# A change to a kernel

A Trainium2 kernel in raw Bass. Each change is traced through the code before it is run; then its result is given, and at the end why.

## The inputs

The reference program's inputs, by name, type and shape:

~~~text
x: float32 [4, 256, 128]
ctx_1024: float32 [4, 256, 128]
g_xattn: float32 [1]
g_ffn: float32 [1]
L0_ffn_router_w: float32 [8, 128]
L0_ffn_actor_w1: float32 [50, 128]
L0_ffn_actor_b1: float32 [50]
L0_ffn_actor_w2: float32 [6, 50]
L0_ffn_actor_b2: float32 [6]
L0_ffn_gate_w: float32 [8, 336, 128]
L0_ffn_up_w: float32 [8, 336, 128]
L0_ffn_down_w: float32 [8, 128, 336]
~~~

## The kernel

This version passes the check below. Parts that the changes do not touch are left out, as marked.

~~~python
from contextlib import ExitStack
import concourse.bass as bass
from concourse import mybir
BATCH, ROWS, DIM = 4, 256, 128
EXPERTS, INNER, MAX_K, ACTOR = 8, 336, 6, 50
P = 128
TILES = BATCH * ROWS // P
HALVES = ROWS // P
LANE_COLS = 16
LANES = ROWS // LANE_COLS
QUAD = 32
LAG = 2
GROUP = 8
RING = 4 * GROUP
STEPS = 288
GROUPS = STEPS // GROUP
TURNS = STEPS // RING
BLOCK = 8
BLOCKS = ROWS // BLOCK
CHUNK_ENDS = [96, 192, 240, 256]
SKEW = LAG * (LANES - 1)
D_WIDTH = ROWS + 2 * SKEW + 4
M_PAD = 32
M_WIDTH = STEPS + M_PAD + 8
SUB = 112
SUBS = INNER // SUB
# ... lines 27 to 34 stand in the diff
          const32, const16, dist_dram, mask_dram, out):
    F32, F16, F32R = mybir.dt.float32, mybir.dt.float16, mybir.dt.float32r
    ALU, ACT, AX = mybir.AluOpType, mybir.ActivationFunctionType, mybir.AxisListType
    with ExitStack() as stack:
        def sb(name, shape, dtype=F32):
            return stack.enter_context(nc.sbuf_tensor(name, shape, dtype))
# ... lines 41 to 50 stand in the diff
        mv = sb("mv", [P, TILES, 2])
        var = sb("var", [P, TILES])
        std = sb("std", [P, TILES])
# ... lines 54 to 75 stand in the diff
        Dk = sb("Dk", [P, LANE_COLS, STEPS])
        Dring = sb("Dring", [P, RING, LANE_COLS])
        ring = sb("ring", [P, RING, LANE_COLS + 1])
# ... lines 79 to 89 stand in the diff
        upsum = sb("upsum", [P, BLOCK, ROWS], F16)
        lab = sb("lab", [P, 2, ROWS + 1], F16)
# ... lines 92 to 94 left out
        junk = sb("junk", [P, ROWS])
        entry0 = sb("entry0", [P, 1])
# ... lines 97 to 108 stand in the diff
        tile1 = [sb(f"tile1_{i}", [P, TILES]) for i in range(6)]
        pair = sb("pair", [P, TILES, EXPERTS, EXPERTS])
        pair2 = sb("pair2", [P, TILES, EXPERTS, EXPERTS])
# ... lines 112 to 123 stand in the diff
        cleared = sem("cleared")
        ring_clear = sem("ring_clear")
# ... lines 126 to 131 stand in the diff
        masks_stored = sem("masks_stored")
        dring_ready = sem("dring_ready")
        sweep = sem("sweep")
        diff_ready = sem("diff_ready")
        signs_ready = sem("signs_ready")
        masks_moved = sem("masks_moved")
# ... lines 138 to 141 left out
        entry_psum, path_ready, attn_psum, x1_ready = map(sem, ("entry_psum", "path_ready", "attn_psum", "x1_ready"))
        var2_ready, std2_ready, xn2_ready = map(sem, ("var2_ready", "std2_ready", "xn2_ready"))
        xT_psum, xT_ready, xT_hi_ready, xT_lo_ready = map(sem, ("xT_psum", "xT_ready", "xT_hi_ready", "xT_lo_ready"))
        router_psum, actor_psum, actor_ready, choice_psum = map(sem, ("router_psum", "actor_psum", "actor_ready", "choice_psum"))
# ... lines 146 to 152 stand in the diff
        ident16 = c16[:, H_IDENT:H_IDENT + P]
        def half16(t, at):
            return t[:, at:at + ROWS]
        units = [(h, e) for h in range(HALVES) for e in range(EXPERTS)]
        @block.sync
        def _(sp):
            sp.dma_start(x[:], x_tok).then_inc(x_in, 16)
            sp.dma_start(c32[:], const32).then_inc(c32_in, 16)
            sp.dma_start(gin[:], gates).then_inc(gates_in, 16)
            for h in range(HALVES):
                sp.wait_ge(dist_ready, BATCH * (h + 1))
# ... lines 164 to 175 stand in the diff
                upto = groups * GROUP + 1
                sp.wait_ge(signs_ready, 2 * groups)
                for b in range(BATCH):
                    dst = bass.AP(mask_dram.tensor, b * 2 * ROWS * M_WIDTH + sent + M_PAD - 1,
# ... lines 180 to 190 left out
            sp.wait_ge(labels_ready, 1)
            for b in range(BATCH):
# ... lines 193 to 205 stand in the diff
                pool.wait_ge(sweep, 3 * GROUP * (group + 1))
                if not head or q_ >= 2:
                    pool.wait_ge(signs_ready, group * 2 - 2)
                left = ring[:, s:s + GROUP, 0:LANE_COLS]
                nc.gpsimd.tensor_tensor(out=diff[:, q_ % 2, 0], in0=left, in1=mring[:, s:s + GROUP, :],
                                        op=ALU.subtract).then_inc(diff_ready, 1)
                nc.gpsimd.tensor_tensor(out=diff[:, q_ % 2, 1], in0=left, in1=ring[:, s:s + GROUP, 1:LANE_COLS + 1],
# ... lines 213 to 218 stand in the diff
                pool.wait_ge(w_hi_ready, k * 2)
                nc.gpsimd.tensor_tensor(out=gu_lo[:, bass.ds(k - 1, 1)], in0=gu_w[:, bass.ds(k - 1, 1)],
# ... lines 221 to 227 left out
            nc.gpsimd.tensor_tensor(out=upsum[:], in0=upsum[:],
                                    in1=half16(c16, H_TWICE2).unsqueeze(1).to_broadcast([P, BLOCK, ROWS]),
                                    op=ALU.add).then_inc(upsum_ready, 1)
# ... lines 231 to 257 stand in the diff
            def dist_group(slot, group_start):
                nc.scalar.activation(Dring[:, slot * GROUP:(slot + 1) * GROUP, :].rearrange("p t j -> p j t"),
                                     Dk[:, :, group_start], ACT.Copy).then_inc(dring_ready, 1)
            def sign_group(half, own, after):
# ... lines 262 to 271 stand in the diff
                    sc.wait_ge(sweep, k * (12 * GROUP) + 3 * GROUP * (s + 1))
# ... lines 273 to 280 stand in the diff
            for pr in range(BLOCK // 2):
                sc.wait_ge(masks_psum, 2 * (pr + 1))
                src = bank[4 + pr][:].bitcast(F16)[:, 0:2 * ROWS].rearrange("p (r j) -> p r j", r=2)
# ... lines 284 to 291 left out
            def silu_tile(v):
                sc.wait_ge(gu_psum, v + 1)
                if v >= 2:
                    sc.wait_ge(act_ready, v - 1)
                nc.scalar.activation(silu[:, v % 2, :], bank[v % 2][0:SUB, :], ACT.Silu).then_inc(silu_ready, 1)
# ... lines 297 to 318 stand in the diff
            def link(ins):
                steps[0] += 1
                ins.then_inc(dve_step, 1)
                dve.wait_ge(dve_step, steps[0])
            def norm(src, own, dst, var_sem, std_sem, out_sem):
# ... lines 324 to 334 left out
                for n in range(TILES):
                    nc.vector.tensor_scalar(dst[:, n, :], src[:, n, :], mv[:, n, 0:1], rstd[:, n:n + 1],
                                            ALU.subtract, ALU.mult).then_inc(out_sem, 1)
            nc.vector.memset(ring[:], FAR).then_inc(ring_clear, 1)
# ... lines 339 to 356 stand in the diff
                before = (u - 1) % RING
                if u % GROUP == GROUP - 1 and (not head or u == RING - 1):
# ... lines 359 to 416 left out
            for r in range(BLOCK - 1, -1, -1):
# ... lines 418 to 423 left out
                                                    scalar=0.0, op0=ALU.mult, op1=ALU.max, accum_out=q[:, r:r + 1]))
                nc.vector.scalar_tensor_tensor(out=path[:, r, :], in0=half16(c16, H_TWICE4), scalar=q[:, r:r + 1],
# ... lines 426 to 435 stand in the diff
                nc.vector.tensor_copy(xT[:, h * 512:(h + 1) * 512], bank[6 + h][:]).then_inc(xT_ready, 1)
                dve.wait_ge(xT_ready, h + 1)
                dve.wait_ge(xT_hi_ready, h + 1)
                nc.vector.tensor_tensor(out=xT_lo[:, h * 512:(h + 1) * 512], in0=xT[:, h * 512:(h + 1) * 512],
                                        in1=xT_hi[:, h * 512:(h + 1) * 512].bitcast(F32), op=ALU.subtract)\
# ... lines 441 to 448 stand in the diff
                nc.vector.tensor_tensor(out=shifted[:], in0=logit[:], in1=wide(top[:], EXPERTS), op=ALU.subtract)\
                    .then_inc(shifted_ready, 1)
                mine = logit[:].unsqueeze(3).to_broadcast([P, TILES, EXPERTS, EXPERTS])
                others = logit[:].unsqueeze(2).to_broadcast([P, TILES, EXPERTS, EXPERTS])
                earlier = c32[:, C_EARLIER:C_EARLIER + 64].rearrange("p (e o) -> p e o", e=EXPERTS)
                link(nc.vector.tensor_tensor(out=pair[:], in0=others, in1=mine, op=ALU.is_equal))
                link(nc.vector.tensor_tensor(out=pair[:], in0=pair[:],
                                             in1=earlier.unsqueeze(1).to_broadcast([P, TILES, EXPERTS, EXPERTS]),
                                             op=ALU.mult))
# ... lines 458 to 463 stand in the diff
                link(nc.vector.tensor_reduce(out=best[:], in_=choice[:], axis=AX.X, op=ALU.max))
                link(nc.vector.tensor_tensor(out=first[:], in0=choice[:], in1=wide(best[:], MAX_K), op=ALU.is_equal))
                order = c32[:, C_ORDER:C_ORDER + MAX_K].unsqueeze(1).to_broadcast([P, TILES, MAX_K])
                link(nc.vector.tensor_tensor(out=first[:], in0=first[:], in1=order, op=ALU.mult))
# ... lines 468 to 478 stand in the diff
                    dve.wait_ge(act_hi_ready, v - 1)
                    dve.wait_ge(act_lo_ready, v - 1)
                nc.vector.tensor_tensor(out=act[:, v % 2, :], in0=silu[:, v % 2, :], in1=bank[2 + v % 2][0:SUB, :],
                                        op=ALU.mult).then_inc(act_ready, 1)
            def low_part(v):
# ... lines 484 to 531 stand in the diff
            pe.wait_ge(xnT_ready, 2)
            for r in range(BLOCK):
                for plane in range(2):
                    for h in range(HALVES):
                        at = (r % 2) * ROWS + h * P
                        src = KT[:, h, plane].rearrange("p b (k r) -> p (b k) r", r=BLOCK)[:, :, r]
                        last = nc.tensor.transpose(bank[plane * 4 + r // 2][:].bitcast(F16)[:, at:at + P], src, ident16)
                last.then_inc(masks_psum, 1)
            pe.wait_ge(entries_ready, BLOCKS - 1)
# ... lines 541 to 555 stand in the diff
                last = nc.tensor.transpose(bank[6 + n // 4][:, (n % 4) * P:(n % 4 + 1) * P], xn[:, n, :], ident)
                if n % 4 == 3:
                    last.then_inc(xT_psum, 1)
            def split_mm(dst, w_hi, w_lo, a_hi, a_lo, start, stop):
                mm(dst, w_hi, a_hi, start=start, stop=False)
                mm(dst, w_hi, a_lo, start=False, stop=False)
                return mm(dst, w_lo, a_hi, start=False, stop=stop)
            def gate_up(v):
                h, e = units[v // SUBS]
                m = v % SUBS
                if v % (SUBS * EXPERTS) == 0:
                    pe.wait_ge(xT_lo_ready, h + 1)
                    pe.wait_ge(xT_hi_ready, h + 1)
                if v >= 2:
                    pe.wait_ge(act_ready, v - 1)
                tok = slice(h * 512, (h + 1) * 512)
                for part in range(2):
                    col = slice(m * SUB, (m + 1) * SUB)
# ... lines 574 to 619 stand in the diff
    p = np.arange(P)
    c32[p, C_IDENT + p] = 1
    c32[p, C_DIAG + p % BLOCKS] = 1
    c32[p // BLOCKS, C_BATCH + p] = 1
# ... lines 624 to 629 stand in the diff
    j = np.arange(ROWS)
# ... lines 631 to 633 left out
def kernel(x, ctx_1024, g_xattn, g_ffn, L0_ffn_router_w, L0_ffn_actor_w1, L0_ffn_actor_b1, L0_ffn_actor_w2,
# ... lines 635 to 639 left out
    c32, c16 = constants()
# ... lines 641 to 660 left out
    dist_dram = nc.dram_tensor("dist_dram", (BATCH * ROWS, D_WIDTH), mybir.dt.float32, kind="Internal").ap()
    mask_dram = nc.dram_tensor("mask_dram", (BATCH, ROWS, 2, M_WIDTH), mybir.dt.float16, kind="Internal").ap()
# ... lines 663 to 666 left out
~~~

## The check

Each version is built for the chip and then run in the instruction-level simulator with its race detector on. The run must end, and the outputs must be finite and agree with the reference within bounds. A version can fail by a data race, a semaphore race, a deadlock, NaN or inf, wrong values, a read of memory that it has not written, or a refusal by the build. The simulator fills memory that was never written with NaN and refuses most reads of bytes that still belong to an earlier tile.

## Change 1, to the kernel above

~~~diff
--- before.py
+++ after.py
@@ -27,8 +27,20 @@
 HALF_TOKENS = BATCH * P
 FAR = 1e30
 LABEL = 1.0 / 1024
-C_IDENT, C_DIAG, C_BATCH, C_EARLIER, C_ORDER, C_FIRST = 0, 128, 160, 288, 352, 360
-C_WIDTH = 361
+ACTOR_PAD = 64
+UNITS = HALVES * EXPERTS
+V_TOTAL = UNITS * SUBS
+V_SCORES = 4
+def v_wide(u):
+    return max(SUBS * u + 3, V_SCORES + 1)
+def v_scale(u):
+    return SUBS * u + 6
+def v_turn(h):
+    return v_scale((h + 1) * EXPERTS - 1) + (2 if h < HALVES - 1 else 0)
+def adds(u):
+    return u - u // EXPERTS
+C_IDENT, C_DIAG, C_BATCH, C_EARLIER, C_ORDER, C_FIRST, C_MINE, C_PICK = 0, 128, 160, 288, 352, 360, 361, 365
+C_WIDTH = 373
 H_IDENT, H_LABEL, H_TWICE, H_TWICE2, H_TWICE4 = 0, 128, 384, 640, 896
 H_WIDTH = 1152
 def build(nc, x_tok, ctx_t, ctx_blk, gates, w_gate, w_up, w_down, w_router, w_a1, b_a1, w_a2, b_a2,
@@ -41,10 +53,10 @@
         def sem(name):
             return stack.enter_context(nc.semaphore(name))
         x = sb("x", [P, TILES, DIM])
-        ctxb = sb("ctxb", [P, BLOCK, DIM])
         c32 = sb("c32", [P, C_WIDTH])
         c16 = sb("c16", [P, H_WIDTH], F16)
         ones = sb("ones", [P, P])
+        warm_in, warm_w = sb("warm_in", [P, 512], F16), sb("warm_w", [P, P], F16)
         gin = sb("gin", [1, 2])
         tg = sb("tg", [P, 2])
         stats = sb("stats", [P, TILES, 6])
@@ -54,22 +66,33 @@
         rstd = sb("rstd", [P, TILES])
         xn = sb("xn", [P, TILES, DIM])
         bb = sb("bb", [P, TILES])
-        KT = sb("KT", [P, HALVES, 2, BATCH, ROWS], F16)
         entry = sb("entry", [BATCH, BLOCKS])
         gu_hi = sb("gu_hi", [P, EXPERTS, 2, INNER], F32R)
+        dn_hi = sb("dn_hi", [SUB, EXPERTS, SUBS * DIM], F32R)
+        with nc.sbuf_tensor("gu_w", [P, EXPERTS, 2, INNER], F32) as gu_w, \
+                nc.sbuf_tensor("dn_w", [SUB, EXPERTS, SUBS * DIM], F32) as dn_w:
+            pass
         gu_lo = sb("gu_lo", [P, EXPERTS, 2, INNER], F32R)
-        dn_hi = sb("dn_hi", [SUB, EXPERTS, SUBS * DIM], F32R)
         dn_lo = sb("dn_lo", [SUB, EXPERTS, SUBS * DIM], F32R)
         wr = sb("wr", [P, EXPERTS])
         wa1 = sb("wa1", [P, ACTOR])
         ba1 = sb("ba1", [ACTOR, 1])
-        wa2 = sb("wa2", [ACTOR, MAX_K])
-        ba2 = sb("ba2", [1, MAX_K])
+        wa2 = sb("wa2", [ACTOR + 1, MAX_K])
+        pick = sb("pick", [2 * EXPERTS, EXPERTS, P], F32R)
+        alignment = ExitStack()
+        def sb(name, shape, dtype=F32):
+            return alignment.enter_context(nc.sbuf_tensor(name, shape, dtype))
+        KT = sb("KT", [P, HALVES, 2, BATCH, ROWS], F16)
+        ctxb = sb("ctxb", [P, BLOCK, DIM])
+        ctx_part = sb("ctx_part", [P, BLOCK, DIM], F32R)
+        ctx_hi = sb("ctx_hi", [P, BLOCK, BATCH, DIM], F32R)
+        ctx_lo = sb("ctx_lo", [P, BLOCK, BATCH, DIM], F32R)
         early = ExitStack()
         def sb(name, shape, dtype=F32):
             return early.enter_context(nc.sbuf_tensor(name, shape, dtype))
         ctxT = sb("ctxT", [P, BATCH * ROWS])
         ctxsq = sb("ctxsq", [P, BATCH * ROWS])
+        ctxsum = sb("ctxsum", [P, BATCH * ROWS])
         sq_junk = sb("sq_junk", [P, DIM])
         xnT = sb("xnT", [P, TILES * P])
         DT = sb("DT", [P, TILES, D_WIDTH])
@@ -79,11 +102,9 @@
         mring = sb("mring", [P, RING, LANE_COLS])
         diff = sb("diff", [P, 2, 2, GROUP, LANE_COLS])
         K = sb("K", [P, LANE_COLS, 2, STEPS + 2], F16)
-        gu_w = sb("gu_w", [P, EXPERTS, 2, INNER])
-        dn_w = sb("dn_w", [SUB, EXPERTS, SUBS * DIM])
         early.close()
         def sb(name, shape, dtype=F32):
-            return stack.enter_context(nc.sbuf_tensor(name, shape, dtype))
+            return alignment.enter_context(nc.sbuf_tensor(name, shape, dtype))
         notleft = sb("notleft", [P, BLOCK, ROWS], F16)
         up = sb("up", [P, BLOCK, ROWS], F16)
         exit2 = sb("exit2", [P, BLOCK, ROWS], F16)
@@ -97,12 +118,15 @@
         junk32 = sb("junk32", [P, BLOCKS])
         within = sb("within", [P, BLOCK, ROWS], F16)
         q = sb("q", [P, BLOCK])
-        path = sb("path", [P, BLOCK, ROWS])
+        path = sb("path", [P, BLOCK, ROWS], F32R)
+        alignment.close()
+        def sb(name, shape, dtype=F32):
+            return stack.enter_context(nc.sbuf_tensor(name, shape, dtype))
         x1 = sb("x1", [P, TILES, DIM])
         xT = sb("xT", [P, TILES * P])
         xT_hi = sb("xT_hi", [P, TILES * P], F32R)
         xT_lo = sb("xT_lo", [P, TILES * P], F32R)
-        actor = sb("actor", [ACTOR, TILES * P])
+        actor = sb("actor", [ACTOR_PAD, TILES * P])
         logit = sb("logit", [P, TILES, EXPERTS])
         shifted = sb("shifted", [P, TILES, EXPERTS])
         prob = sb("prob", [P, TILES, EXPERTS])
@@ -112,12 +136,17 @@
         rank = sb("rank", [P, TILES, EXPERTS])
         choice = sb("choice", [P, TILES, MAX_K])
         first = sb("first", [P, TILES, MAX_K])
-        score = sb("score", [P, TILES, EXPERTS])
         silu = sb("silu", [SUB, 2, HALF_TOKENS])
         act = sb("act", [SUB, 2, HALF_TOKENS])
         act_hi = sb("act_hi", [SUB, 2 * SUBS, HALF_TOKENS], F32R)
         act_lo = sb("act_lo", [SUB, 2 * SUBS, HALF_TOKENS], F32R)
-        acc = sb("acc", [P, TILES, DIM])
+        score_r = sb("score_r", [P, TILES, EXPERTS], F32R)
+        score2 = sb("score2", [P, TILES, 2 * EXPERTS])
+        scoreT = sb("scoreT", [2 * EXPERTS, TILES * P], F32R)
+        score_wide = sb("score_wide", [P, 2, HALF_TOKENS])
+        scaled = sb("scaled", [P, 2, HALF_TOKENS])
+        acc = sb("acc", [P, HALVES, HALF_TOKENS])
+        result = sb("result", [P, TILES, DIM])
         bank = [stack.enter_context(nc.psum_tensor(f"bank{i}", [P, 512], F32)) for i in range(8)]
         x_in, ctx_in, c32_in, c16_in, ctxb_in = map(sem, ("x_in", "ctx_in", "c32_in", "c16_in", "ctxb_in"))
         gates_in, weights_in, router_in = map(sem, ("gates_in", "weights_in", "router_in"))
@@ -126,6 +155,9 @@
         dve_step = sem("dve_step")
         var_ready, std_ready, xn_ready = map(sem, ("var_ready", "std_ready", "xn_ready"))
         bb_ready, xnT_psum, xnT_ready, ctxsq_ready = map(sem, ("bb_ready", "xnT_psum", "xnT_ready", "ctxsq_ready"))
+        ctxsum_psum, ctxsum_ready, act_step = map(sem, ("ctxsum_psum", "ctxsum_ready", "act_step"))
+        warm_clear = sem("warm_clear")
+        warm = sem("warm")
         gate_psum, gate_ready = map(sem, ("gate_psum", "gate_ready"))
         dot_psum, sqdist_ready, dist_ready = map(sem, ("dot_psum", "sqdist_ready", "dist_ready"))
         dist_stored, lanes_in = sem("dist_stored"), sem("lanes_in")
@@ -146,7 +178,13 @@
         shifted_ready, exp_ready = sem("shifted_ready"), sem("exp_ready")
         gu_psum, silu_ready, act_ready, act_hi_ready, act_lo_ready = map(
             sem, ("gu_psum", "silu_ready", "act_ready", "act_hi_ready", "act_lo_ready"))
-        down_psum, acc_ready, out_done = map(sem, ("down_psum", "acc_ready", "out_done"))
+        down_psum, scaled_ready, acc_ready, out_done = map(sem, ("down_psum", "scaled_ready", "acc_ready", "out_done"))
+        ctx_hi_ready, ctx_low, ctx_lo_ready = map(sem, ("ctx_hi_ready", "ctx_low", "ctx_lo_ready"))
+        pick_ready, score_ready, scoreT_psum, scoreT_ready = map(
+            sem, ("pick_ready", "score_ready", "scoreT_psum", "scoreT_ready"))
+        wide_psum, wide_ready = sem("wide_psum"), sem("wide_ready")
+        actor_ones = sem("actor_ones")
+        acc_psum, result_ready = sem("acc_psum"), sem("result_ready")
         stack.enter_context(nc.allow_non_contiguous_dma(reason="single columns of small operands"))
         block = stack.enter_context(nc.Block())
         ident = c32[:, C_IDENT:C_IDENT + P]
@@ -164,12 +202,24 @@
                 sp.dma_start(bass.AP(dist_dram.tensor, h * P * D_WIDTH,
                                      [[D_WIDTH, P], [ROWS * D_WIDTH, BATCH], [1, D_WIDTH]]),
                              DT[:, h * BATCH:(h + 1) * BATCH, :]).then_inc(dist_stored, 16)
-            sp.wait_ge(dist_stored, 16 * HALVES)
-            sp.wait_ge(cleared, 1)
-            for b in range(BATCH):
-                src = bass.AP(dist_dram.tensor, b * ROWS * D_WIDTH + SKEW,
-                              [[LANE_COLS * D_WIDTH - LAG, LANES], [D_WIDTH, LANE_COLS], [1, STEPS]])
-                sp.dma_start(Dk[b * QUAD:b * QUAD + LANES, :, :], src).then_inc(lanes_in, 16)
+            for h in range(HALVES):
+                sp.wait_ge(dist_stored, 16 * (h + 1))
+                sp.wait_ge(cleared, 2)
+                lane0, step0 = h * LANES // HALVES, h * LAG * LANES // HALVES
+                for b in range(BATCH):
+                    src = bass.AP(dist_dram.tensor,
+                                  b * ROWS * D_WIDTH + lane0 * (LANE_COLS * D_WIDTH - LAG) + SKEW + step0,
+                                  [[LANE_COLS * D_WIDTH - LAG, LANES // HALVES], [D_WIDTH, LANE_COLS], [1, STEPS - step0]])
+                    lanes = slice(b * QUAD + lane0, b * QUAD + lane0 + LANES // HALVES)
+                    sp.dma_start(Dk[lanes, :, step0:STEPS], src).then_inc(lanes_in, 16)
+            sp.dma_start(c16[:], const16).then_inc(c16_in, 16)
+            sp.dma_start(ctxb[:], ctx_blk).then_inc(ctxb_in, 16)
+            sp.dma_start(gu_w[:, :, 0, :], w_gate).then_inc(weights_in, 16)
+            sp.dma_start(gu_w[:, :, 1, :], w_up).then_inc(weights_in, 16)
+            sp.dma_start(dn_w[:], w_down).then_inc(weights_in, 16)
+            for dst, src in ((wr[:], w_router), (wa1[:], w_a1), (ba1[:], b_a1), (wa2[0:ACTOR, :], w_a2),
+                             (wa2[ACTOR:ACTOR + 1, :], b_a2)):
+                sp.dma_start(dst, src).then_inc(router_in, 16)
             begin, sent = 0, 0
             for chunk, end in enumerate(CHUNK_ENDS):
                 groups = -(-(end + SKEW) // GROUP)
@@ -193,13 +243,15 @@
                 sp.dma_start(block_map[b:b + 1, :, :], lab[b * BLOCKS:(b + 1) * BLOCKS, 0, 1:ROWS + 1])\
                   .then_inc(map_moved, 16)
             for h in range(HALVES):
-                sp.wait_ge(acc_ready, BATCH * EXPERTS * (h + 1))
-                sp.dma_start(out[:, h], acc[:, h * BATCH:(h + 1) * BATCH, :]).then_inc(out_done, 16)
+                sp.wait_ge(result_ready, h + 1)
+                sp.dma_start(out[:, h], result[:, h * BATCH:(h + 1) * BATCH, :]).then_inc(out_done, 16)
             sp.wait_ge(out_done, 16 * HALVES)
         @block.gpsimd
         def _(pool):
+            nc.gpsimd.memset(warm_in[:], 0.0).then_inc(warm_clear, 1)
+            nc.gpsimd.memset(warm_w[:], 0.0).then_inc(warm_clear, 1)
+            nc.gpsimd.memset(ones[:], 1.0).then_inc(cleared, 1)
             nc.gpsimd.memset(Dk[:], FAR).then_inc(cleared, 1)
-            nc.gpsimd.memset(ones[:], 1.0).then_inc(cleared, 1)
             nc.gpsimd.memset(K[:, :, :, 0:2], 0.0).then_inc(cleared, 1)
             def group_diffs(q_, group, head):
                 s = q_ * GROUP
@@ -213,6 +265,9 @@
                                         op=ALU.subtract).then_inc(diff_ready, 1)
             for q_ in range(4):
                 group_diffs(q_, q_, True)
+            pool.wait_ge(ctx_hi_ready, 1)
+            nc.gpsimd.tensor_tensor(out=ctxb[:], in0=ctxb[:], in1=ctx_part[:].bitcast(F32), op=ALU.subtract)\
+                .then_inc(ctx_low, 1)
             with pool.Fori(1, TURNS) as k:
                 for q_ in range(4):
                     group_diffs(q_, k * 4 + q_, False)
@@ -231,27 +286,40 @@
             pool.wait_ge(upsum_ready, 1)
             pool.wait_ge(notleft_ready, BLOCK // 2)
             nc.gpsimd.tensor_tensor(out=exit2[:], in0=upsum[:], in1=notleft[:], op=ALU.mult).then_inc(exit_ready, 1)
+            pool.wait_ge(x1_ready, 1)
+            nc.gpsimd.memset(actor[32:ACTOR_PAD, :], 1.0).then_inc(actor_ones, 1)
+            for u in range(UNITS):
+                h, e = units[u]
+                if 0 < e < EXPERTS - 1:
+                    pool.wait_ge(scaled_ready, u + 1)
+                    if e > 1:
+                        pool.wait_ge(acc_ready, adds(u) - 1)
+                    nc.gpsimd.tensor_tensor(out=acc[:, h], in0=acc[:, h], in1=scaled[:, u % 2], op=ALU.add)\
+                        .then_inc(acc_ready, 1)
         @block.scalar
         def _(sc):
             sc.dma_start(ctxT[:], ctx_t).then_inc(ctx_in, 16)
-            sc.dma_start(c16[:], const16).then_inc(c16_in, 16)
-            sc.dma_start(ctxb[:], ctx_blk).then_inc(ctxb_in, 16)
-            sc.dma_start(gu_w[:, :, 0, :], w_gate).then_inc(weights_in, 16)
-            sc.dma_start(gu_w[:, :, 1, :], w_up).then_inc(weights_in, 16)
-            sc.dma_start(dn_w[:], w_down).then_inc(weights_in, 16)
-            for dst, src in ((wr, w_router), (wa1, w_a1), (ba1, b_a1), (wa2, w_a2), (ba2, b_a2)):
-                sc.dma_start(dst[:], src).then_inc(router_in, 16)
-            sc.wait_ge(gate_psum, 1)
-            nc.scalar.activation(tg[:], bank[6][:, 0:2], ACT.Tanh).then_inc(gate_ready, 1)
+            sc.wait_ge(cleared, 1)
+            nc.scalar.activation(std[:], ones[:, 0:TILES], ACT.Sqrt).then_inc(act_step, 1)
+            sc.wait_ge(act_step, 1)
             sc.wait_ge(var_ready, 1)
             nc.scalar.activation(std[:], var[:], ACT.Sqrt).then_inc(std_ready, 1)
-            for n in range(TILES):
-                sc.wait_ge(xn_ready, n + 1)
-                if n:
-                    sc.wait_ge(bb_ready, n)
-                nc.scalar.activation(sq_junk[:], xn[:, n, :], ACT.Square, accum_out=bb[:, n:n + 1]).then_inc(bb_ready, 1)
-            sc.wait_ge(xnT_psum, TILES)
-            nc.scalar.activation(xnT[:, 512:1024], bank[1][:], ACT.Copy).then_inc(xnT_ready, 1)
+            sc.wait_ge(ctx_in, 16)
+            nc.scalar.activation(ctxsq[:], ctxT[:], ACT.Square).then_inc(ctxsq_ready, 1)
+            def token_squares(h):
+                for n in range(h * BATCH, (h + 1) * BATCH):
+                    sc.wait_ge(xn_ready, n + 1)
+                    if n:
+                        sc.wait_ge(bb_ready, n)
+                    nc.scalar.activation(sq_junk[:], xn[:, n, :], ACT.Square, accum_out=bb[:, n:n + 1]).then_inc(bb_ready, 1)
+            token_squares(0)
+            for h in range(HALVES):
+                sc.wait_ge(xnT_psum, BATCH * (h + 1))
+                nc.scalar.activation(xnT[:, h * 512:(h + 1) * 512], bank[h][:], ACT.Copy).then_inc(xnT_ready, 1)
+            for h in range(2):
+                sc.wait_ge(ctxsum_psum, h + 1)
+                nc.scalar.activation(ctxsum[:, h * 512:(h + 1) * 512], bank[6 + h][:], ACT.Copy).then_inc(ctxsum_ready, 1)
+            token_squares(1)
             for n in range(TILES):
                 sc.wait_ge(sqdist_ready, n + 1)
                 nc.scalar.activation(DT[:, n, SKEW:SKEW + ROWS], DT[:, n, SKEW:SKEW + ROWS], ACT.Sqrt).then_inc(dist_ready, 1)
@@ -262,10 +330,20 @@
                 for plane, cols in ((0, own), (1, after)):
                     nc.scalar.activation(K[:, :, plane, cols], diff[:, half, plane].rearrange("p t j -> p j t"), ACT.Sign)\
                         .then_inc(signs_ready, 1)
-            sc.wait_ge(lanes_in, 16 * BATCH)
             for g in range(4):
+                sc.wait_ge(lanes_in, 16 * BATCH * (1 if g < LAG * LANES // HALVES // GROUP else HALVES))
                 dist_group(g, slice(g * GROUP, (g + 1) * GROUP))
-            sc.wait_ge(weights_in, 48)
+            sc.wait_ge(ctxb_in, 16)
+            sc.wait_ge(c32_in, 16)
+            nc.scalar.activation(ctx_part[:], ctxb[:], ACT.Copy).then_inc(ctx_hi_ready, 1)
+            sc.wait_ge(ctx_hi_ready, 1)
+            for b in range(BATCH):
+                nc.scalar.activation(ctx_hi[:, :, b, :], ctx_part[:].bitcast(F32), ACT.Copy,
+                                     scale=c32[:, C_MINE + b:C_MINE + b + 1]).then_inc(ctx_hi_ready, 1)
+            nc.scalar.activation(pick[:], c32[0:2 * EXPERTS, C_PICK:C_PICK + EXPERTS].unsqueeze(2)
+                                 .to_broadcast([2 * EXPERTS, EXPERTS, P]), ACT.Copy).then_inc(pick_ready, 1)
+            sc.wait_ge(gate_psum, 1)
+            nc.scalar.activation(tg[:], bank[1][:, 0:2], ACT.Tanh).then_inc(gate_ready, 1)
             sc.wait_ge(cleared, 3)
             with sc.Fori(0, TURNS - 1) as k:
                 for s in range(4):
@@ -273,8 +351,13 @@
                     dist_group(s, bass.ds(k * RING + (RING + s * GROUP), GROUP))
                     sc.wait_ge(diff_ready, k * 8 + 2 * (s + 1))
                     sign_group(s % 2, bass.ds(k * RING + (s * GROUP + 1), GROUP), bass.ds(k * RING + (s * GROUP + 2), GROUP))
+                sc.wait_ge(weights_in, 48)
                 nc.scalar.activation(gu_hi[:, bass.ds(k, 1)], gu_w[:, bass.ds(k, 1)], ACT.Copy).then_inc(w_hi_ready, 1)
                 nc.scalar.activation(dn_hi[:, bass.ds(k, 1)], dn_w[:, bass.ds(k, 1)], ACT.Copy).then_inc(w_hi_ready, 1)
+            sc.wait_ge(ctx_low, 1)
+            for b in range(BATCH):
+                nc.scalar.activation(ctx_lo[:, :, b, :], ctxb[:], ACT.Copy,
+                                     scale=c32[:, C_MINE + b:C_MINE + b + 1]).then_inc(ctx_lo_ready, 1)
             for g in range(GROUPS - 4, GROUPS):
                 sc.wait_ge(diff_ready, 2 * (g + 1))
                 sign_group(g % 2, slice(g * GROUP + 1, (g + 1) * GROUP + 1), slice(g * GROUP + 2, (g + 1) * GROUP + 2))
@@ -297,22 +380,33 @@
             def high_part(v):
                 sc.wait_ge(act_ready, v + 1)
                 if v >= 2 * SUBS:
-                    sc.wait_ge(down_psum, v // SUBS - 1)
+                    sc.wait_ge(down_psum, v - 2 * SUBS + 1)
                 nc.scalar.activation(act_hi[:, v % (2 * SUBS), :], act[:, v % 2, :], ACT.Copy).then_inc(act_hi_ready, 1)
-            total = len(units) * SUBS
-            for v in range(total):
-                silu_tile(v)
-                if v:
+            for v in range(v_wide(UNITS - 1) + 2):
+                if 1 <= v <= V_TOTAL:
                     high_part(v - 1)
+                if v == V_SCORES + 1:
+                    for h in range(HALVES):
+                        sc.wait_ge(scoreT_psum, h + 1)
+                        nc.scalar.activation(scoreT[:, h * 512:(h + 1) * 512], bank[6 + h][0:2 * EXPERTS, :], ACT.Copy)\
+                            .then_inc(scoreT_ready, 1)
+                for u in range(UNITS):
+                    if v == v_wide(u) + 1:
+                        sc.wait_ge(wide_psum, u + 1)
+                        if u >= 2:
+                            sc.wait_ge(scaled_ready, u - 1)
+                        nc.scalar.activation(score_wide[:, u % 2], bank[6][:], ACT.Copy).then_inc(wide_ready, 1)
+                if v < V_TOTAL:
+                    silu_tile(v)
                 if v == 1:
+                    sc.wait_ge(actor_ones, 1)
                     for h in range(HALVES):
                         sc.wait_ge(actor_psum, h + 1)
                         sc.wait_ge(router_in, 80)
-                        nc.scalar.activation(actor[:, h * 512:(h + 1) * 512], bank[7][0:ACTOR, :], ACT.Gelu_apprx_tanh,
+                        nc.scalar.activation(actor[0:ACTOR, h * 512:(h + 1) * 512], bank[4 + h][0:ACTOR, :], ACT.Gelu_apprx_tanh,
                                              bias=ba1[:, 0:1]).then_inc(actor_ready, 1)
                     sc.wait_ge(shifted_ready, 1)
                     nc.scalar.activation(prob[:], shifted[:], ACT.Exp).then_inc(exp_ready, 1)
-            high_part(total - 1)
         @block.vector
         def _(dve):
             steps = [0]
@@ -339,18 +433,17 @@
             nc.vector.memset(DT[:], FAR).then_inc(ring_clear, 1)
             dve.wait_ge(x_in, 16)
             norm(x, None, xn, var_ready, std_ready, xn_ready)
-            dve.wait_ge(ctx_in, 16)
-            nc.vector.scalar_tensor_tensor(out=ctxsq[:], in0=ctxT[:], scalar=-0.5, in1=ctxT[:], op0=ALU.mult,
-                                           op1=ALU.mult).then_inc(ctxsq_ready, 1)
-            dve.wait_ge(xnT_psum, TILES // 2)
-            nc.vector.tensor_copy(xnT[:, 0:512], bank[0][:]).then_inc(xnT_ready, 1)
             dve.wait_ge(ring_clear, 2)
             for n in range(TILES):
+                b = n % BATCH
                 dve.wait_ge(dot_psum, n // 2 * 2 + 2)
+                dve.wait_ge(ctxsum_ready, b // 2 + 1)
+                link(nc.vector.scalar_tensor_tensor(
+                    out=DT[:, n, SKEW:SKEW + ROWS], in0=bank[2 + n // 2][:, (n % 2) * ROWS:(n % 2 + 1) * ROWS], scalar=-2.0,
+                    in1=ctxsum[:, b * ROWS:(b + 1) * ROWS], op0=ALU.mult, op1=ALU.add))
                 dve.wait_ge(bb_ready, n + 1)
-                link(nc.vector.tensor_scalar(DT[:, n, SKEW:SKEW + ROWS], bank[2 + n // 2][:, (n % 2) * ROWS:(n % 2 + 1) * ROWS],
-                                             -2.0, bb[:, n:n + 1], ALU.mult, ALU.add))
-                nc.vector.tensor_scalar(DT[:, n, SKEW:SKEW + ROWS], DT[:, n, SKEW:SKEW + ROWS], 0.0, None, ALU.max).then_inc(sqdist_ready, 1)
+                nc.vector.tensor_scalar(DT[:, n, SKEW:SKEW + ROWS], DT[:, n, SKEW:SKEW + ROWS], bb[:, n:n + 1], 0.0,
+                                        ALU.add, ALU.max).then_inc(sqdist_ready, 1)
             quarter = list(range(QUAD))
             mask = [QUAD - 1] + quarter[:-1]
             def sweep_step(u, base, group, head):
@@ -426,10 +519,12 @@
                                                in1=within[:, r, :], op0=ALU.is_gt, op1=ALU.mult).then_inc(path_ready, 1)
             dve.wait_ge(gate_ready, 1)
             dve.wait_ge(attn_psum, 1)
-            for n in range(TILES):
-                nc.vector.scalar_tensor_tensor(out=x1[:, n, :], in0=bank[n][:, 0:DIM], scalar=tg[:, 0:1],
-                                               in1=x[:, n, :], op0=ALU.mult, op1=ALU.add).then_inc(x1_ready, 1)
-            dve.wait_ge(x1_ready, TILES)
+            for h in range(HALVES):
+                tiles = slice(h * BATCH, (h + 1) * BATCH)
+                nc.vector.scalar_tensor_tensor(out=x1[:, tiles, :], in0=bank[h][:].rearrange("p (b d) -> p b d", b=BATCH),
+                                               scalar=tg[:, 0:1], in1=x[:, tiles, :], op0=ALU.mult, op1=ALU.add)\
+                    .then_inc(x1_ready, 1)
+            dve.wait_ge(x1_ready, HALVES)
             norm(x1, None, xn, var2_ready, std2_ready, xn2_ready)
             for h in range(HALVES):
                 dve.wait_ge(xT_psum, h + 1)
@@ -441,8 +536,8 @@
                     .then_inc(xT_lo_ready, 1)
             def wide(a, n):
                 return a.unsqueeze(2).to_broadcast([P, TILES, n])
-            def router():
-                top, total, inv, best, where, spare = tile1
+            top, total_prob, inv, best, where, spare = tile1
+            def ranks():
                 dve.wait_ge(router_psum, 1)
                 link(nc.vector.tensor_copy(logit[:], bank[6][:, 0:64].rearrange("p (n e) -> p n e", n=TILES)))
                 link(nc.vector.tensor_reduce(out=top[:], in_=logit[:], axis=AX.X, op=ALU.max))
@@ -458,6 +553,7 @@
                 link(nc.vector.tensor_tensor(out=pair2[:], in0=others, in1=mine, op=ALU.is_gt))
                 link(nc.vector.tensor_tensor(out=pair[:], in0=pair[:], in1=pair2[:], op=ALU.add))
                 link(nc.vector.tensor_reduce(out=rank[:], in_=pair[:], axis=AX.X, op=ALU.add))
+            def counts():
                 dve.wait_ge(choice_psum, 1)
                 link(nc.vector.tensor_scalar(choice[:], bank[7][:, 0:64].rearrange("p (n e) -> p n e", n=TILES)[:, :, 0:MAX_K],
                                              -30.0, 30.0, ALU.max, ALU.min))
@@ -468,11 +564,16 @@
                 link(nc.vector.tensor_reduce(out=where[:], in_=first[:], axis=AX.X, op=ALU.max))
                 link(nc.vector.tensor_tensor(out=rank[:], in0=rank[:], in1=wide(where[:], EXPERTS), op=ALU.add))
                 link(nc.vector.tensor_scalar(rank[:], rank[:], MAX_K + 1.0, tg[:, 1:2], ALU.is_lt, ALU.mult))
+            def scores():
                 dve.wait_ge(exp_ready, 1)
-                link(nc.vector.tensor_reduce(out=total[:], in_=prob[:], axis=AX.X, op=ALU.add))
-                link(nc.vector.reciprocal(inv[:], total[:]))
+                link(nc.vector.tensor_reduce(out=total_prob[:], in_=prob[:], axis=AX.X, op=ALU.add))
+                link(nc.vector.reciprocal(inv[:], total_prob[:]))
                 link(nc.vector.tensor_tensor(out=prob[:], in0=prob[:], in1=wide(inv[:], EXPERTS), op=ALU.mult))
-                link(nc.vector.tensor_tensor(out=score[:], in0=prob[:], in1=rank[:], op=ALU.mult))
+                link(nc.vector.tensor_tensor(out=prob[:], in0=prob[:], in1=rank[:], op=ALU.mult))
+                link(nc.vector.tensor_copy(score_r[:], prob[:]))
+                link(nc.vector.tensor_copy(score2[:, :, 0:EXPERTS], score_r[:].bitcast(F32)))
+                nc.vector.tensor_tensor(out=score2[:, :, EXPERTS:2 * EXPERTS], in0=prob[:], in1=score_r[:].bitcast(F32),
+                                        op=ALU.subtract).then_inc(score_ready, 1)
             def product(v):
                 dve.wait_ge(silu_ready, v + 1)
                 if v >= 2:
@@ -484,48 +585,77 @@
                 dve.wait_ge(act_ready, v + 1)
                 dve.wait_ge(act_hi_ready, v + 1)
                 if v >= 2 * SUBS:
-                    dve.wait_ge(down_psum, v // SUBS - 1)
+                    dve.wait_ge(down_psum, v - 2 * SUBS + 1)
                 slot = v % (2 * SUBS)
                 nc.vector.tensor_tensor(out=act_lo[:, slot, :], in0=act[:, v % 2, :],
                                         in1=act_hi[:, slot, :].bitcast(F32), op=ALU.subtract).then_inc(act_lo_ready, 1)
-            def accumulate(u):
+            def scale(u):
                 h, e = units[u]
-                dve.wait_ge(down_psum, u + 1)
-                if e:
-                    dve.wait_ge(acc_ready, BATCH * u)
-                for b in range(BATCH):
-                    n = h * BATCH + b
-                    nc.vector.scalar_tensor_tensor(out=acc[:, n, :], in0=bank[4 + u % 2][:, b * DIM:(b + 1) * DIM],
-                                                   scalar=score[:, n, e:e + 1], in1=(acc if e else x1)[:, n, :],
-                                                   op0=ALU.mult, op1=ALU.add).then_inc(acc_ready, 1)
-            total = len(units) * SUBS
-            for v in range(total):
-                product(v)
-                if v:
+                dve.wait_ge(down_psum, SUBS * (u + 1))
+                dve.wait_ge(wide_ready, u + 1)
+                if u >= 2 and adds(u - 2):
+                    dve.wait_ge(acc_ready, adds(u - 2))
+                dst = scaled[:, u % 2] if e else acc[:, h]
+                nc.vector.tensor_tensor(out=dst, in0=bank[4 + u % 2][:], in1=score_wide[:, u % 2], op=ALU.mult)\
+                    .then_inc(scaled_ready, 1)
+                if e == EXPERTS - 1:
+                    dve.wait_ge(scaled_ready, u + 1)
+                    dve.wait_ge(acc_ready, adds(u) - 1)
+                    nc.vector.tensor_tensor(out=acc[:, h], in0=acc[:, h], in1=scaled[:, u % 2], op=ALU.add)\
+                        .then_inc(acc_ready, 1)
+            def finish(h):
+                dve.wait_ge(acc_psum, h + 1)
+                tiles = slice(h * BATCH, (h + 1) * BATCH)
+                nc.vector.tensor_tensor(out=result[:, tiles, :], in0=bank[7][:].rearrange("p (b d) -> p b d", b=BATCH),
+                                        in1=x1[:, tiles, :], op=ALU.add).then_inc(result_ready, 1)
+            for v in range(v_turn(HALVES - 1) + 1):
+                if 1 <= v <= V_TOTAL:
                     low_part(v - 1)
+                if v < V_TOTAL:
+                    product(v)
                 if v == 1:
-                    router()
-                if v >= 5 and v % SUBS == SUBS - 1:
-                    accumulate(v // SUBS - 1)
-            low_part(total - 1)
-            accumulate(len(units) - 1)
+                    ranks()
+                if v == 2:
+                    counts()
+                if v == 3:
+                    scores()
+                for u in range(UNITS):
+                    if v == v_scale(u):
+                        scale(u)
+                for h in range(HALVES - 1):
+                    if v == v_turn(h) + 1:
+                        finish(h)
+            finish(HALVES - 1)
         @block.tensor
         def _(pe):
             mm = nc.tensor.matmul
-            pe.wait_ge(cleared, 2)
+            def warm_up(count):
+                for _ in range(count):
+                    last = mm(bank[0][:], warm_w[:], warm_in[:], start=True, stop=True)
+                last.then_inc(warm, 1)
+            pe.wait_ge(warm_clear, 2)
+            warm_up(8)
+            pe.wait_ge(cleared, 1)
+            pe.wait_ge(c32_in, 16)
+            for n in range(BATCH):
+                pe.wait_ge(xn_ready, n + 1)
+                nc.tensor.transpose(bank[0][:, n * P:(n + 1) * P], xn[:, n, :], ident).then_inc(xnT_psum, 1)
+            pe.wait_ge(ctxsq_ready, 1)
+            for h in range(2):
+                mm(bank[6 + h][:], ones[:], ctxsq[:, h * 512:(h + 1) * 512], start=True, stop=True).then_inc(ctxsum_psum, 1)
+            def dots(h):
+                pe.wait_ge(xnT_ready, h + 1)
+                for b in range(BATCH):
+                    n = h * BATCH + b
+                    mm(bank[2 + n // 2][:, (n % 2) * ROWS:(n % 2 + 1) * ROWS], xnT[:, n * P:(n + 1) * P],
+                       ctxT[:, b * ROWS:(b + 1) * ROWS], start=True, stop=True).then_inc(dot_psum, 1)
+            for n in range(BATCH, TILES):
+                pe.wait_ge(xn_ready, n + 1)
+                nc.tensor.transpose(bank[1][:, (n - BATCH) * P:(n - BATCH + 1) * P], xn[:, n, :], ident).then_inc(xnT_psum, 1)
+            for h in range(HALVES):
+                dots(h)
             pe.wait_ge(gates_in, 16)
-            mm(bank[6][:, 0:2], ones[0:1, :], gin[:], start=True, stop=True).then_inc(gate_psum, 1)
-            pe.wait_ge(c32_in, 16)
-            for n in range(TILES):
-                pe.wait_ge(xn_ready, n + 1)
-                nc.tensor.transpose(bank[n // 4][:, (n % 4) * P:(n % 4 + 1) * P], xn[:, n, :], ident).then_inc(xnT_psum, 1)
-            pe.wait_ge(ctxsq_ready, 1)
-            pe.wait_ge(xnT_ready, 2)
-            for n in range(TILES):
-                b = n % BATCH
-                dst = bank[2 + n // 2][:, (n % 2) * ROWS:(n % 2 + 1) * ROWS]
-                mm(dst, xnT[:, n * P:(n + 1) * P], ctxT[:, b * ROWS:(b + 1) * ROWS], start=True, stop=False)
-                mm(dst, ones[:], ctxsq[:, b * ROWS:(b + 1) * ROWS], start=False, stop=True).then_inc(dot_psum, 1)
+            mm(bank[1][:, 0:2], ones[0:1, :], gin[:], start=True, stop=True).then_inc(gate_psum, 1)
             pe.wait_ge(c16_in, 16)
             pe.wait_ge(masks_moved, 16 * 2 * HALVES * len(CHUNK_ENDS))
             pe.wait_ge(sqdist_ready, TILES)
@@ -541,15 +671,16 @@
             pe.wait_ge(gate_ready, 1)
             mm(bank[6][:, 0:BLOCKS], c32[0:BATCH, C_BATCH:C_BATCH + P], entry[:], start=True, stop=True)\
                 .then_inc(entry_psum, 1)
-            pe.wait_ge(ctxb_in, 16)
+            pe.wait_ge(ctx_hi_ready, 1 + BATCH)
+            pe.wait_ge(ctx_lo_ready, BATCH)
             pe.wait_ge(up_ready, BLOCK // 2)
             pe.wait_ge(notleft_ready, BLOCK // 2)
             for i, r in enumerate(range(BLOCK - 1, -1, -1)):
                 pe.wait_ge(path_ready, i + 1)
                 for h in range(HALVES):
-                    for b in range(BATCH):
-                        last = mm(bank[h * BATCH + b][:, 0:DIM], path[b * QUAD:(b + 1) * QUAD, r, h * P:(h + 1) * P],
-                                  ctxb[b * QUAD:(b + 1) * QUAD, r, :], start=(i == 0), stop=(i == BLOCK - 1))
+                    tok = path[:, r, h * P:(h + 1) * P]
+                    mm(bank[h][:], tok, ctx_hi[:, r], start=(i == 0), stop=False)
+                    last = mm(bank[h][:], tok, ctx_lo[:, r], start=False, stop=(i == BLOCK - 1))
             last.then_inc(attn_psum, 1)
             for n in range(TILES):
                 pe.wait_ge(xn2_ready, n + 1)
@@ -574,46 +705,65 @@
                     last = split_mm(bank[2 * part + v % 2][0:SUB, :], gu_hi[:, e, part, col], gu_lo[:, e, part, col],
                                     xT_hi[:, tok], xT_lo[:, tok], True, True)
                 last.then_inc(gu_psum, 1)
-            def down(u):
+            def down(v):
+                u, m = v // SUBS, v % SUBS
                 h, e = units[u]
-                pe.wait_ge(act_hi_ready, SUBS * (u + 1))
-                pe.wait_ge(act_lo_ready, SUBS * (u + 1))
-                if u >= 2:
-                    pe.wait_ge(acc_ready, BATCH * (u - 1))
-                for b in range(BATCH):
-                    for m in range(SUBS):
-                        slot = (u * SUBS + m) % (2 * SUBS)
-                        tok, col = slice(b * P, (b + 1) * P), slice(m * DIM, (m + 1) * DIM)
-                        last = split_mm(bank[4 + u % 2][:, b * DIM:(b + 1) * DIM], act_hi[:, slot, tok],
-                                        act_lo[:, slot, tok], dn_hi[:, e, col], dn_lo[:, e, col],
-                                        m == 0, m == SUBS - 1)
-                last.then_inc(down_psum, 1)
+                pe.wait_ge(act_hi_ready, v + 1)
+                pe.wait_ge(act_lo_ready, v + 1)
+                if m == 0 and u >= 2:
+                    pe.wait_ge(scaled_ready, u - 1)
+                slot, col = v % (2 * SUBS), slice(m * DIM, (m + 1) * DIM)
+                split_mm(bank[4 + u % 2][:], dn_hi[:, e, col], dn_lo[:, e, col], act_hi[:, slot, :], act_lo[:, slot, :],
+                         m == 0, m == SUBS - 1).then_inc(down_psum, 1)
+            def router_actor():
+                pe.wait_ge(router_in, 80)
+                pe.wait_ge(xT_ready, HALVES)
+                pe.wait_ge(xT_hi_ready, HALVES)
+                for h in range(HALVES):
+                    mm(bank[4 + h][0:ACTOR, :], wa1[:], xT[:, h * 512:(h + 1) * 512], start=True, stop=True)\
+                        .then_inc(actor_psum, 1)
+                for n in range(TILES):
+                    last = mm(bank[6][:, n * EXPERTS:(n + 1) * EXPERTS], xT[:, n * P:(n + 1) * P], wr[:],
+                              start=True, stop=True)
+                last.then_inc(router_psum, 1)
+                pe.wait_ge(actor_ready, HALVES)
+                for n in range(TILES):
+                    dst = bank[7][:, n * EXPERTS:n * EXPERTS + MAX_K]
+                    last = mm(dst, actor[0:ACTOR + 1, n * P:(n + 1) * P], wa2[:], start=True, stop=True)
+                last.then_inc(choice_psum, 1)
             pe.wait_ge(w_lo_ready, 2 * EXPERTS)
-            for u in range(len(units)):
-                for m in range(SUBS):
-                    gate_up(u * SUBS + m)
-                    if u and m == 1:
-                        down(u - 1)
-                    if u == 0 and m == 1:
-                        pe.wait_ge(router_in, 80)
-                        pe.wait_ge(xT_ready, HALVES)
-                        pe.wait_ge(xT_hi_ready, HALVES)
-                        for n in range(TILES):
-                            last = mm(bank[6][:, n * EXPERTS:(n + 1) * EXPERTS], xT[:, n * P:(n + 1) * P], wr[:],
-                                      start=True, stop=True)
-                        last.then_inc(router_psum, 1)
-                        for h in range(HALVES):
-                            if h:
-                                pe.wait_ge(actor_ready, h)
-                            mm(bank[7][0:ACTOR, :], wa1[:], xT[:, h * 512:(h + 1) * 512], start=True, stop=True)\
-                                .then_inc(actor_psum, 1)
-                        pe.wait_ge(actor_ready, HALVES)
-                        for n in range(TILES):
-                            dst = bank[7][:, n * EXPERTS:n * EXPERTS + MAX_K]
-                            mm(dst, actor[:, n * P:(n + 1) * P], wa2[:], start=True, stop=False)
-                            last = mm(dst, ones[0:1, :], ba2[:], start=False, stop=True)
-                        last.then_inc(choice_psum, 1)
-            down(len(units) - 1)
+            for v in range(v_turn(HALVES - 1) + 1):
+                if v < V_TOTAL:
+                    gate_up(v)
+                if 2 <= v < V_TOTAL + 2:
+                    down(v - 2)
+                if v == 1:
+                    router_actor()
+                if v == V_SCORES:
+                    pe.wait_ge(score_ready, 1)
+                    for h in range(HALVES):
+                        for b in range(BATCH):
+                            last = nc.tensor.transpose(bank[6 + h][0:2 * EXPERTS, b * P:(b + 1) * P],
+                                                       score2[:, h * BATCH + b, :], ident)
+                        last.then_inc(scoreT_psum, 1)
+                for u in range(UNITS):
+                    if v == v_wide(u):
+                        if u:
+                            pe.wait_ge(wide_ready, u)
+                        else:
+                            pe.wait_ge(scoreT_ready, HALVES)
+                            pe.wait_ge(pick_ready, 1)
+                        h, e = units[u]
+                        mm(bank[6][:], pick[:, e, :], scoreT[:, h * 512:(h + 1) * 512], start=True, stop=True)\
+                            .then_inc(wide_psum, 1)
+                for h in range(HALVES):
+                    if v == v_turn(h):
+                        pe.wait_ge(acc_ready, adds((h + 1) * EXPERTS - 1))
+                        if h:
+                            pe.wait_ge(result_ready, h)
+                        for b in range(BATCH):
+                            last = nc.tensor.transpose(bank[7][:, b * P:(b + 1) * P], acc[:, h, b * P:(b + 1) * P], ident)
+                        last.then_inc(acc_psum, 1)
 def constants():
     import numpy as np
     c32 = np.zeros((P, C_WIDTH), np.float32)
@@ -624,6 +774,8 @@
     e = np.arange(EXPERTS)
     c32[:, C_EARLIER:C_EARLIER + 64] = (e[None, :] < e[:, None]).reshape(-1)
     c32[:, C_ORDER:C_ORDER + MAX_K] = MAX_K - np.arange(MAX_K)
+    c32[p, C_MINE + p // QUAD] = 1
+    c32[p, C_PICK + p % EXPERTS] = 1
     c32[:, C_FIRST] = np.where(p % QUAD == 0, 0.0, FAR)
     c16 = np.zeros((P, H_WIDTH), np.float16)
     c16[p, H_IDENT + p] = 1
~~~

### Trace

1. Hunks in order.
- Constants: unit, turn and add-count helpers; C_MINE and C_PICK widen c32 to 373.
- Buffers: gu_w/dn_w open and close before gu_lo/dn_lo. KT, ctxb and the ctx parts join an `alignment` stack. New: warm_in, warm_w, pick, ctxsum, score_r, score2, scoreT, score_wide, scaled, result. wa2 gets a bias row.
- SP: lane loads split by half (`dist_stored`, `lanes_in`); constant and weight loads move here.
- Pool: reordered memsets, ctx_low subtract, actor ones, acc adds.
- ACT: Sqrt preload, ctxsq, ctxsum, split lanes waits, ctx_hi/lo, pick, score copies.
- DVE: distances from ctxsum, merged x1, ranks/counts/scores, scale, finish.
- PE: warm-up, ctxsum, gate in bank1, attention in banks 0 and 1, transposed down, score widening, final transposes.

2. Space in bytes. Base: x 4096, c32 1492, c16 2304, ones 512, warm 1280, small items about 370, xn 4096, gu_hi+gu_lo 43008, dn_hi+dn_lo 24576, weights 260, entry 128, bb and pick about 4128: about 86248. First alignment part: 8192+4096+4096+16384+16384 = 49152. Early: 12288+512+4096+10240+18432+2048+2176+2048+2048+18560 = 72448. The peak is 207848, against about 208 KiB. It fits with about 5,000 bytes left.

3. Does gu_lo destroy gu_w too early? Equal sizes put gu_lo[k] exactly on gu_w[k] and dn_lo on dn_w. Pool subtracts slice k-1 elementwise in place after `pool.wait_ge(w_hi_ready, k * 2)`, so ACT has finished reading that slice. ACT's own reads sit behind `sc.wait_ge(weights_in, 48)`. No byte is lost.

4. Late buffers over the alignment area: x1 and xT cover KT, xT_hi covers ctxb, actor and silu cover ctx_hi, act_hi and act_lo reach ctx_lo and beyond. Their first writers follow `dve.wait_ge(attn_psum, 1)`, or x1_ready, or gu_psum, all after PE's last attention matmul. Pool's actor memset waits for x1_ready 1, which is behind the same wait.

5. Front PE/ACT order. PE transposes n=0..3 into bank0, writes ctxsum to banks 6 and 7, transposes n=4..7 into bank1, then dots. ACT needs xnT_psum 4, then 8, then ctxsum_psum; none waits on dots. DVE needs dot_psum, ctxsum_ready, bb_ready; token_squares(1) comes after the ctxsum copies. No cycle. The gate write to bank1 follows `pe.wait_ge(xnT_ready, h + 1)` with h=1, so ACT's copy out of it is done. The later mask transposes into bank1 come after masks_moved, which rests on signs ACT issues after the Tanh; ScalarE is strict FIFO.

6. The split lane loads. SP issues both DT stores, each `.then_inc(dist_stored, 16)`, with only dist_ready waits before them: 4, then 8. It then does `sp.wait_ge(dist_stored, 16 * (h + 1))`. At h=0 the wait is for 16 while two DMAs can be in flight and the semaphore can reach 32. Which increments can meet 16? Store 0 alone, store 1 alone, or a mixture such as 9+7 engine completions. The removed line waited for 32, the full total, so only both complete stores could meet it.

7. Does the shared SP queue close this? The Trainium skill's DMA page states that completion is not FIFO per issuing engine, and that two in-flight DMAs sharing a semaphore can satisfy a lower threshold early; HWDGE also writes 16-k at once. Both stores have 128 partitions on the DT side and 128 rows on the DRAM side, so up to 16 engines each finish independently. The h=0 lane loads can then read dist_dram rows that store 0 has not finished writing. No other wait separates them: `cleared` 2 concerns memsets only.

8. The same shape recurs at lanes_in. SP issues four loads for h=0, then four for h=1 once dist_stored reaches 32, with no lanes_in wait between. ACT waits `16 * BATCH * (1 if g < 2 else HALVES)`: 64 for g=0,1, 128 for g=2,3. With eight DMAs able to add up to 128, 64 can come partly from h=1 loads while an h=0 load is unfinished. Dk columns 0..15 of lanes 0..7 would then be read early. The h=1 loads write columns 16..287 only, so the columns are disjoint, but that does not repair the count.

9. Do other new counters share the flaw? weights_in 48 and router_in 80 are full totals. acc_ready has two writers: Pool for e=1..6, DVE for e=7. Pool's u=9 add needs scaled_ready 10, and scale(9) waited acc_ready adds(7)=7, so the increments are ordered. cleared is Pool only.

10. Tail trips. v=1: router_actor uses banks 4, 5, 6, 7; actor_ready 2 precedes down(0) at v=2 in bank4. v=4: PE needs score_ready, produced at DVE v=3 from silu 4 and gu_psum 4, both issued by then. v=5: wide(0) waits scoreT_ready 2, made by ACT at v=5 after high_part(4). u=0 scale is at DVE v=6 with down_psum 3 and wide_ready 1. Middle: scale(9) writes scaled[1] after adds(7)=7; scale(10) writes scaled[0] after adds(8)=7. Last: scale(15) at v=51 waits down_psum 48, then acc_ready 13; PE waits 14 and result_ready 1; finish(1) follows. No cycle appears, and bank7's reuse is closed by result_ready.

11. Values. ctxsum - 2·dot + bb is the squared distance as before. C_MINE makes ctx block diagonal over 32-partition quadrants, replacing per-batch matmuls. pick[k,e]=1 for k%8==e adds the score's high and low rows. actor row 50 holds 1.0 from the memset, under actor_ones, and wa2 row 50 is b_a2, both written before use.

12. Forecast: the buffers, banks and tail hold. The first weak point met is `dist_stored` at 16, then `lanes_in` at 64: waits that different DMA completions can satisfy. A detector that does not take one queue's DMAs as finishing in order should report a semaphore race. The main doubt is that it may treat that queue as ordered.

Verdict before the run: it fails with a semaphore race (chance of passing: 36 in 100).

### Result

The version failed with a semaphore race.

~~~text
SemaphoreRace: SP (I-60) waits for semaphore $128 dist_stored >= 16, which can be met by SP (I-56) (incremented it to 16) and also by SP (I-58) (incremented it to 32): on hardware the wait may pass after either.
~~~

## Trying a fix

Step 6 names this fault: I-60 is the h=0 `dist_stored` wait for 16, while I-56 and I-58 are the two stores, bringing the count to 16 and 32. Step 8's `lanes_in` wait for 64 has the same slip. Each half needs its own semaphores.

~~~diff
--- before.py
+++ after.py
@@ -161,5 +161,6 @@
         gate_psum, gate_ready = map(sem, ("gate_psum", "gate_ready"))
         dot_psum, sqdist_ready, dist_ready = map(sem, ("dot_psum", "sqdist_ready", "dist_ready"))
-        dist_stored, lanes_in = sem("dist_stored"), sem("lanes_in")
+        dist_stored = [sem(f"dist_stored{h}") for h in range(HALVES)]
+        lanes_in = [sem(f"lanes_in{h}") for h in range(HALVES)]
         masks_stored = sem("masks_stored")
         dring_ready = sem("dring_ready")
@@ -202,7 +203,7 @@
                 sp.dma_start(bass.AP(dist_dram.tensor, h * P * D_WIDTH,
                                      [[D_WIDTH, P], [ROWS * D_WIDTH, BATCH], [1, D_WIDTH]]),
-                             DT[:, h * BATCH:(h + 1) * BATCH, :]).then_inc(dist_stored, 16)
+                             DT[:, h * BATCH:(h + 1) * BATCH, :]).then_inc(dist_stored[h], 16)
             for h in range(HALVES):
-                sp.wait_ge(dist_stored, 16 * (h + 1))
+                sp.wait_ge(dist_stored[h], 16)
                 sp.wait_ge(cleared, 2)
                 lane0, step0 = h * LANES // HALVES, h * LAG * LANES // HALVES
@@ -212,5 +213,5 @@
                                   [[LANE_COLS * D_WIDTH - LAG, LANES // HALVES], [D_WIDTH, LANE_COLS], [1, STEPS - step0]])
                     lanes = slice(b * QUAD + lane0, b * QUAD + lane0 + LANES // HALVES)
-                    sp.dma_start(Dk[lanes, :, step0:STEPS], src).then_inc(lanes_in, 16)
+                    sp.dma_start(Dk[lanes, :, step0:STEPS], src).then_inc(lanes_in[h], 16)
             sp.dma_start(c16[:], const16).then_inc(c16_in, 16)
             sp.dma_start(ctxb[:], ctx_blk).then_inc(ctxb_in, 16)
@@ -332,5 +333,6 @@
                         .then_inc(signs_ready, 1)
             for g in range(4):
-                sc.wait_ge(lanes_in, 16 * BATCH * (1 if g < LAG * LANES // HALVES // GROUP else HALVES))
+                for h in range(1 if g < LAG * LANES // HALVES // GROUP else HALVES):
+                    sc.wait_ge(lanes_in[h], 16 * BATCH)
                 dist_group(g, slice(g * GROUP, (g + 1) * GROUP))
             sc.wait_ge(ctxb_in, 16)
~~~

Each `dist_stored[h]` now counts one store and reaches 16 only through it; each `lanes_in[h]` reaches 64 only through all four of its loads. Groups 2 and 3 wait for both halves. Two more semaphores and no SBUF bytes are added. The risks are a left-out line that uses an old name, and a second fault in the reordered front, the shared buffers or the tail, which the first message may have hidden. Chance of passing: 66 in 100.

The patched version passed the check.

The run confirms that the patched version passes the check; it was not run on a chip. The patch cures the fault and gives up nothing: each half's lane loads still start after their own store, and groups 0 and 1 still wait for half 0 only. "Each half needs its own semaphores" is too strong: waiting for the full totals would also do, at the loss of that overlap. No run tested the `lanes_in` split alone.

## Why change 1 failed

A wait that counts DMA increments is safe from an increment that it did not count only if that increment is ordered after the wait or after the increments that it counted. The second store's was ordered after neither: the Trainium skill's DMA page states that completion is not FIFO per issuing engine. Before the change, the full total `16 * HALVES` protected these lines. A chip could be harmed too: the h=0 lane loads could read rows that store 0 has not yet landed.

The trace in hindsight. Steps 6 and 7 decided it. Step 7 and step 6's mixture of completions hold. Step 6's "store 1 alone" is false on a chip: with 128 rows on both sides each store runs on all 16 engines, and on each engine store 1's strongly ordered increment lands only after store 0's. Step 5's order through `masks_moved` leans partly on left-out lines. The result settles step 12's doubt for this wait: the detector does not treat the two stores' increments on one semaphore as ordered, though both are on one queue. Step 8's second fault, `lanes_in`, was not reported in the failing run; the patched version gives each half its own semaphore there too.

To carry over. For each wait below a DMA semaphore's full total, check that every increment it does not count is ordered after the wait or after the increments it counts; if one is not, give each stage its own semaphore, wait for the full total, or issue the later DMA after the wait.
